# A change to a kernel

A Trainium2 kernel in Tile for eight cores. Each change is traced through the code before it is run; then its result is given, and at the end why.

## The inputs

From the reference program:

~~~python
kernel_name = 'mk_xattn_ffn_d2_seqx_r2_778531'
~~~

The reference program's inputs, by name, type and shape, before any split over the cores:

~~~text
x: bfloat16 [8, 512, 512]
ctx_768: bfloat16 [8, 512, 384]
L0_xattn_Wv: bfloat16 [256, 512]
L0_xattn_bv: bfloat16 [256]
L0_xattn_Wt: bfloat16 [256, 384]
L0_xattn_bt: bfloat16 [256]
L0_ffn_w1: bfloat16 [2048, 512]
L0_ffn_conv_w: bfloat16 [2048, 1, 3]
L0_ffn_conv_b: bfloat16 [2048]
L0_ffn_w2: bfloat16 [512, 2048]
L1_xattn_w_q: bfloat16 [512, 512]
L1_xattn_b_q: bfloat16 [512]
L1_xattn_w_k: bfloat16 [384, 512]
L1_xattn_b_k: bfloat16 [512]
L1_xattn_w_v: bfloat16 [384, 512]
L1_xattn_b_v: bfloat16 [512]
L1_xattn_w_o: bfloat16 [512, 512]
L1_xattn_b_o: bfloat16 [512]
L1_ffn_W_r: bfloat16 [512, 512]
L1_ffn_W_k: bfloat16 [512, 512]
L1_ffn_W_v: bfloat16 [512, 512]
L1_ffn_mu_r: bfloat16 [512]
L1_ffn_mu_k: bfloat16 [512]
~~~

## The kernel

This version passes the check below.

~~~python
from contextlib import ExitStack
from concourse import mybir
from concourse.masks import make_identity
F32 = mybir.dt.float32
BF16 = mybir.dt.bfloat16
U16 = mybir.dt.uint16
FP16 = mybir.dt.float16
ALU = mybir.AluOpType
ACT = mybir.ActivationFunctionType
AX = mybir.AxisListType
P = 128
GROUPS = [list(range(8))]
MAGIC = 12582912.0
EIGHT = ("core_a", "core_b", "hbm")
def input_shard_spec():
    return {
        "x": (EIGHT, None, None),
        "ctx_768": (EIGHT, None, None),
        "L0_ffn_w1": (EIGHT, None),
        "L0_ffn_w2": (None, EIGHT),
        "L1_ffn_W_r": (EIGHT, None),
        "L1_ffn_W_k": (EIGHT, None),
        "L1_ffn_W_v": (EIGHT, None),
    }
def kernel(tc, ins, outs):
    nc = tc.nc
    V, S, G, T = nc.vector, nc.scalar, nc.gpsimd, nc.tensor
    out = outs[0]
    with (
        tc.sbuf_pool(name="const", bufs=1) as cp,
        tc.sbuf_pool(name="work", bufs=2) as wp,
        tc.psum_pool(name="ps", bufs=1) as pp,
        ExitStack() as stack,
    ):
        def c(name, shape, dt=BF16):
            return cp.tile(shape, dt, name=name, tag=name)
        def w(name, shape, dt=BF16, bufs=2):
            return wp.tile(shape, dt, name=name, tag=name, bufs=bufs)
        def ca(name, shape, tag, dt=BF16):
            return cp.tile(shape, dt, name=name, tag=tag)
        def f512(name="f512"):
            return wp.tile([P, 512], F32, name=name, tag="f512", bufs=6)
        def one(shape, dt=F32):
            return pp.tile(shape, dt, name="one", tag="one", bufs=8)
        def send(cc, k, dst, src):
            return cc.remote_dma_broadcast_einops(dst, src, remote_sem=cc.sems[k], repeat="R p f -> S p R f")
        x_sb = ca("x_sb", [P, 4, 512], "x_sb")
        xr_ = ins["x"][0].rearrange("(i p) d -> p i d", p=P)
        nc.sync.dma_start(out=x_sb[:, 0:2, :], in_=xr_[:, 0:2, :])
        ctx = c("ctx", [P, 4, 384])
        nc.scalar.dma_start(out=ctx[:], in_=ins["ctx_768"][0].rearrange("(i p) d -> p i d", p=P))
        nc.sync.dma_start(out=x_sb[:, 2:4, :], in_=xr_[:, 2:4, :])
        Wt = c("Wt", [P, 2, 384])
        nc.scalar.dma_start(out=Wt[:], in_=ins["L0_xattn_Wt"][:, :].rearrange("(a p) d -> p a d", p=P))
        Wv = ca("Wv", [P, 2, 512], "Wv")
        nc.sync.dma_start(out=Wv[:], in_=ins["L0_xattn_Wv"][:, :].rearrange("(a p) d -> p a d", p=P))
        pro = ca("pro", [P, 4, 1024], "pro")
        w1s = pro[:, 0].rearrange("p (a d) -> p a d", a=2)
        nc.scalar.dma_start(out=w1s, in_=ins["L0_ffn_w1"][:, :].rearrange("(a p) d -> p a d", p=P))
        w2s = pro[:, 1].rearrange("p (a d) -> p a d", a=4)
        nc.sync.dma_start(out=w2s, in_=ins["L0_ffn_w2"][:, :].rearrange("(a p) h -> p a h", p=P))
        vecs0 = c("vecs0", [4, P])
        nc.gpsimd.dma_start(out=vecs0[0:2, :], in_=ins["L0_xattn_bv"][:].rearrange("(a p) -> a p", p=P))
        nc.gpsimd.dma_start(out=vecs0[2:4, :], in_=ins["L0_xattn_bt"][:].rearrange("(a p) -> a p", p=P))
        wrk = c("wrk", [P, 512])
        nc.scalar.dma_start(out=wrk[0:64, :], in_=ins["L1_ffn_W_r"][:, :])
        nc.sync.dma_start(out=wrk[64:128, :], in_=ins["L1_ffn_W_k"][:, :])
        wvv = c("wvv", [64, 512])
        nc.sync.dma_start(out=wvv[:], in_=ins["L1_ffn_W_v"][:, :])
        cw = c("cw", [16, 384])
        nc.sync.dma_start(out=cw[:], in_=ins["L0_ffn_conv_w"][:, :, :].rearrange("(a p) o j -> a (p o j)", p=P))
        wk = c("wk", [P, 3, 512])
        nc.sync.dma_start(out=wk[:], in_=ins["L1_xattn_w_k"][:, :].rearrange("(a p) d -> p a d", p=P))
        wvx = c("wvx", [P, 3, 512])
        nc.sync.dma_start(out=wvx[:], in_=ins["L1_xattn_w_v"][:, :].rearrange("(a p) d -> p a d", p=P))
        NV = 36
        vo = {}
        vecs = c("vecs", [NV, P])
        r0 = 0
        for nm, n in (("L0_ffn_conv_b", 16), ("L1_xattn_b_k", 4), ("L1_xattn_b_q", 4),
                      ("L1_xattn_b_v", 4), ("L1_ffn_mu_r", 4), ("L1_ffn_mu_k", 4)):
            nc.sync.dma_start(out=vecs[r0:r0 + n, :], in_=ins[nm][:].rearrange("(a p) -> a p", p=P))
            vo[nm] = r0
            r0 += n
        wq = c("wq", [P, 4, 512])
        nc.sync.dma_start(out=wq[:], in_=ins["L1_xattn_w_q"][:, :].rearrange("(a p) d -> p a d", p=P))
        wo = c("wo", [P, 4, 512])
        nc.sync.dma_start(out=wo[:], in_=ins["L1_xattn_w_o"][:, :].rearrange("(a p) d -> p a d", p=P))
        bo = c("bo", [P, 512])
        nc.sync.dma_start(out=bo[:], in_=ins["L1_xattn_b_o"][:].unsqueeze(0).to_broadcast([P, 512]))
        ident = c("ident", [P, P])
        make_identity(nc, ident[:])
        onesf = c("onesf", [P, P], F32)
        V.memset(onesf[:], 1.0)
        ones = c("ones", [P, P])
        V.memset(ones[:], 1.0)
        pick = c("pick", [P, 4, 32])
        G.memset(pick[:], 0.0)
        for g in range(4):
            G.memset(pick[:, g, :].rearrange("p (a b) -> p a b", b=4)[:, :, g:g + 1], 1.0)
        nhalf = c("nhalf", [P, 4], F32)
        G.memset(nhalf[:], -0.5)
        x3T = c("x3T", [P, 4, 514])
        G.memset(x3T[:, :, 0:2], 0.0)
        hsb = [ca(f"hs{k}", [P, 2, 514], f"hs{k}") for k in range(2)]
        for k in range(2):
            G.memset(hsb[k][:, :, 0:1], 0.0)
            G.memset(hsb[k][:, :, 513:514], 0.0)
        def col(nm, i):
            return vcol[:, vo[nm] + i:vo[nm] + i + 1]
        w12T = cp.tile([P, 16, 1024], BF16, name="w12T", tag="w12T")
        w1T = w12T[:, 0:8, :]
        w2T = w12T[:, 8:16, :]
        wffT = c("wffT", [P, 8, 768])
        totg = c("totg", [16, 8, 2], F32)
        wcc = stack.enter_context(tc.collective(replica_groups=GROUPS, shared_outs=[totg[:], w1T, w2T, wffT[:]], sems=4))
        def ev(eng, dst, src):
            if eng is S:
                S.copy(out=dst, in_=src)
            else:
                V.tensor_copy(dst, src)
        def normed(srcs):
            n = len(srcs)
            mv = w("mv", [P, 2, 2], F32, 6)
            for k, s in enumerate(srcs):
                st = w("bnst", [P, 6], F32, 4)
                V.bn_stats(out=st[:], in_=s)
                V.bn_aggr(out=mv[:, k, :], in_=st[:])
            rstd = w("rstd", [P, 2, 2], F32, 6)
            G.tensor_scalar(out=rstd[:, 1, 0:n], in0=mv[:, 0:n, 1], scalar1=1e-5, scalar2=None, op0=ALU.add)
            G.tensor_tensor(out=rstd[:, 0, 0:n], in0=rstd[:, 1, 0:n], in1=nhalf[:, 0:n], op=ALU.pow)
            xns = []
            for k, s in enumerate(srcs):
                xn = w("xn", [P, 512], BF16, 4)
                V.tensor_scalar(out=xn[:], in0=s, scalar1=mv[:, k, 0:1], scalar2=rstd[:, 0, k:k + 1], op0=ALU.subtract, op1=ALU.mult)
                xns.append(xn)
            return xns
        def flip(dst, srcs, nk, eng):
            n = len(srcs)
            ps = one([P, nk, n, P], BF16)
            for i, s in enumerate(srcs):
                for kt in range(nk):
                    T.transpose(ps[:, kt, i, :], s[:, kt * P:(kt + 1) * P], ident[:])
            ev(eng, dst, ps[:].rearrange("p k n f -> p k (n f)"))
        ctxT = c("ctxT", [P, 3, 512])
        xT = ca("xT", [P, 4, 512], "xT")
        WtT = ca("WtT", [P, 3, 256], "WtT")
        WvT = ca("WvT", [P, 4, 256], "WvT")
        pabs = c("pabs", [P, 2], F32)
        xn01 = normed([x_sb[:, i, :] for i in (0, 1)])
        xn23 = normed([x_sb[:, i, :] for i in (2, 3)])
        for k in range(2):
            junk = w("ta", [P, 1024], BF16, 3)
            S.activation(junk[:], pro[:, k], ACT.Abs, accum_out=pabs[:, k:k + 1])
        flip(ctxT[:, :, 0:256], [ctx[:, i, :] for i in (0, 1)], 3, V)
        flip(xT[:, :, 0:256], xn01, 4, S)
        flip(ctxT[:, :, 256:512], [ctx[:, i, :] for i in (2, 3)], 3, V)
        vps = one([P, 4], BF16)
        T.transpose(vps[:], vecs0[:], ident[0:4, 0:4])
        bvt = c("bvt", [P, 4], F32)
        V.tensor_copy(bvt[:], vps[:])
        flip(WtT[:], [Wt[:, a, :] for a in range(2)], 3, V)
        flip(xT[:, :, 256:512], xn23, 4, S)
        flip(WvT[:], [Wv[:, a, :] for a in range(2)], 4, V)
        ps = one([P, 2])
        T.matmul(ps[0:16, :], lhsT=onesf[:, 0:16], rhs=pabs[:], start=True, stop=True)
        tot = c("tot", [16, 2], F32)
        V.tensor_copy(tot[:], ps[0:16, :])
        inc0 = send(wcc, 3, totg[:], tot[:])
        wcc.wait_inc(wcc.sems[3], inc0, acquire=[totg[:]])
        w1raw = pro[:, 2]
        w2raw = pro[:, 3]
        ps = one([P, 4, 2, P], BF16)
        for kt in range(4):
            for a in range(2):
                T.transpose(ps[:, kt, a, :], w1s[:, a, kt * P:(kt + 1) * P], ident[:])
        S.copy(out=w1raw, in_=ps[:].rearrange("p k a f -> p (k a f)"))
        def project(dst, b0, wT, src, nk):
            y2 = w("ta", [P, 2, 512], BF16, 3)
            for m in range(2):
                ps = one([P, 512])
                for kt in range(nk):
                    T.matmul(ps[:], lhsT=wT[:, kt, m * P:(m + 1) * P], rhs=src[:, kt, :], start=kt == 0, stop=kt == nk - 1)
                bias = bvt[:, b0 + m:b0 + m + 1]
                V.tensor_scalar(out=dst[:, m, :], in0=ps[:], scalar1=bias, scalar2=None, op0=ALU.add)
                S.activation(y2[:, m, :], ps[:], ACT.Square, bias=bias)
            return y2
        def inv_norm(nm, y2):
            ps = one([P, 4])
            for i in range(4):
                for m in range(2):
                    T.matmul(ps[:, i:i + 1], lhsT=y2[:, m, i * P:(i + 1) * P], rhs=ones[:, 0:1], start=m == 0, stop=m == 1)
            ss = c(nm + "s", [P, 4], F32)
            V.tensor_scalar(out=ss[:], in0=ps[:], scalar1=1e-30, scalar2=None, op0=ALU.max)
            r = c(nm + "r", [P, 4], F32)
            G.tensor_tensor(out=r[:], in0=ss[:], in1=nhalf[:], op=ALU.pow)
            return ss, r
        tT = c("tT", [P, 2, 512])
        vT = c("vT", [P, 2, 512])
        t2 = project(tT, 2, WtT, ctxT, 3)
        v2 = project(vT, 0, WvT, xT, 4)
        ts_, rt = inv_norm("t", t2)
        vs_, rv = inv_norm("v", v2)
        rtp = one([P, 512])
        for i in range(4):
            dg = w("dgf", [P, P], F32, 4)
            V.tensor_scalar(out=dg[:], in0=ident[:], scalar1=rt[:, i:i + 1], scalar2=None, op0=ALU.mult)
            T.matmul(rtp[:, i * P:(i + 1) * P], lhsT=onesf[:], rhs=dg[:], start=True, stop=True)
        rts_ = ca("rts", [P, 512], "Wv", F32)
        S.copy(out=rts_[:], in_=rtp[:])
        si = c("si", [P, 4], F32)
        V.scalar_tensor_tensor(out=si[:], in0=vs_[:], scalar=1e8, in1=rv[:], op0=ALU.mult, op1=ALU.mult)
        tsum = c("tsum", [1, 2], F32)
        V.tensor_reduce(out=tsum[:], in_=totg[0:1].rearrange("p r f -> p f r"), axis=AX.X, op=ALU.add)
        ps = one([P, 2])
        T.matmul(ps[:], lhsT=onesf[0:1, :], rhs=tsum[:], start=True, stop=True)
        th = c("th", [P, 2], F32)
        V.tensor_scalar(out=th[:], in0=ps[:], scalar1=0.5 / (2048 * 512), scalar2=0.5e-5, op0=ALU.mult, op1=ALU.max)
        nth = c("nth", [P, 2], F32)
        V.tensor_scalar(out=nth[:], in0=th[:], scalar1=-1.0, scalar2=None, op0=ALU.mult)
        mean = c("mean", [P, 2], F32)
        V.tensor_scalar(out=mean[:], in0=th[:], scalar1=2.0, scalar2=None, op0=ALU.mult)
        def ternary(k, flat):
            ta = w("ta", [P, 1024], BF16, 3)
            tb = w("ta", [P, 1024], BF16, 3)
            V.tensor_scalar(out=ta[:], in0=flat, scalar1=th[:, k:k + 1], scalar2=None, op0=ALU.is_gt)
            V.tensor_scalar(out=tb[:], in0=flat, scalar1=nth[:, k:k + 1], scalar2=None, op0=ALU.is_lt)
            t = pro[:, k]
            V.tensor_tensor(out=t, in0=ta[:], in1=tb[:], op=ALU.subtract)
            return t
        inc1 = send(wcc, 0, w1T, ternary(0, w1raw))
        x1 = c("x1", [P, 4, 512], F32)
        xqT = ca("xqT", [P, 4, 512], "xqT")
        sm = c("sm", [P, 4, 8], F32)
        psds = []
        for i in range(4):
            ps = one([P, 512])
            for m in range(2):
                T.matmul(ps[:], lhsT=vT[:, m, i * P:(i + 1) * P], rhs=tT[:, m, :], start=m == 0, stop=m == 1)
            psds.append(ps)
        ps = one([P, NV], BF16)
        T.transpose(ps[:], vecs[:], ident[0:NV, 0:NV])
        vcol = c("vcol", [P, NV], F32)
        V.tensor_copy(vcol[:], ps[:])
        ps = one([P, 3, 16], BF16)
        for j in range(3):
            T.transpose(ps[:, j, :], cw[:].rearrange("a (p j) -> a p j", j=3)[:, :, j], ident[0:16, 0:16])
        cwc = c("cwc", [P, 16, 3])
        V.tensor_copy(cwc[:], ps[:].rearrange("p j m -> p m j"))
        kT = c("kT", [P, 4, 512])
        vat = c("vat", [P, 4, 512])
        def key_value(i):
            ps = one([P, 512])
            for kt in range(3):
                T.matmul(ps[:], lhsT=wk[:, kt, i * P:(i + 1) * P], rhs=ctxT[:, kt, :], start=kt == 0, stop=kt == 2)
            S.activation(kT[:, i, :], ps[:], ACT.Identity, bias=col("L1_xattn_b_k", i))
            ps = one([P, 512])
            for kt in range(3):
                T.matmul(ps[:], lhsT=ctxT[:, kt, i * P:(i + 1) * P], rhs=wvx[:, kt, :], start=kt == 0, stop=kt == 2)
            S.copy(out=vat[:, i, :], in_=ps[:])
        ds = []
        for i in range(4):
            A = f512()
            V.scalar_tensor_tensor(out=A[:], in0=rts_[:], scalar=si[:, i:i + 1], in1=psds[i][:], op0=ALU.min, op1=ALU.mult)
            V.scalar_tensor_tensor(out=x1[:, i, :], in0=A[:], scalar=rv[:, i:i + 1], in1=x_sb[:, i, :], op0=ALU.mult, op1=ALU.add, accum_out=sm[:, i, 0:1])
            V.tensor_scalar(out=sm[:, i, 1:2], in0=sm[:, i, 0:1], scalar1=-1.0 / 512, scalar2=None, op0=ALU.mult)
            d = f512()
            ds.append(d)
            S.activation(d[:], x1[:, i, :], ACT.Identity, bias=sm[:, i, 1:2])
            jk = w("jk", [P, 512])
            S.activation(jk[:], d[:], ACT.Square, accum_out=sm[:, i, 2:3])
            key_value(i)
            if i % 2 == 1:
                pr = slice(i - 1, i + 1)
                G.tensor_scalar(out=sm[:, pr, 3], in0=sm[:, pr, 2], scalar1=1.0 / 512, scalar2=1e-5, op0=ALU.mult, op1=ALU.add)
                G.tensor_tensor(out=sm[:, pr, 3], in0=sm[:, pr, 3], in1=nhalf[:, 0:2], op=ALU.pow)
        for pr in range(2):
            tl = (pr * 2, pr * 2 + 1)
            lo, hi = tl[0], tl[1] + 1
            for i in tl:
                V.tensor_reduce(out=sm[:, i, 4:5], in_=ds[i][:], axis=AX.X, op=ALU.max, apply_absolute_value=True)
            r_ = sm[:, lo:hi, 3]
            V.tensor_tensor(out=sm[:, lo:hi, 5], in0=sm[:, lo:hi, 4], in1=r_, op=ALU.mult)
            V.tensor_scalar(out=sm[:, lo:hi, 5], in0=sm[:, lo:hi, 5], scalar1=1e-5, scalar2=1.0 / 127.0, op0=ALU.max, op1=ALU.mult)
            V.reciprocal(out=sm[:, lo:hi, 6], in_=sm[:, lo:hi, 5])
            V.tensor_tensor(out=sm[:, lo:hi, 7], in0=sm[:, lo:hi, 6], in1=r_, op=ALU.mult)
            xqs = []
            for i in tl:
                d = ds[i]
                V.tensor_scalar(out=d[:], in0=d[:], scalar1=sm[:, i, 7:8], scalar2=MAGIC, op0=ALU.mult, op1=ALU.add)
                xq = w("xn", [P, 512], BF16, 4)
                V.tensor_scalar(out=xq[:], in0=d[:], scalar1=MAGIC, scalar2=sm[:, i, 5:6], op0=ALU.subtract, op1=ALU.mult)
                xqs.append(xq)
            flip(xqT[:, :, lo * P:hi * P], xqs, 4, S)
        ps = one([P, 2, 4, P], BF16)
        for hh in range(2):
            for a in range(4):
                T.transpose(ps[:, hh, a, :], w2s[:, a, hh * P:(hh + 1) * P], ident[:])
        S.copy(out=w2raw, in_=ps[:].rearrange("p k a f -> p (k a f)"))
        inc2 = send(wcc, 1, w2T, ternary(1, w2raw))
        cws = c("cws", [P, 16, 3], F32)
        V.tensor_scalar(out=cws[:], in0=cwc[:], scalar1=mean[:, 0:1], scalar2=None, op0=ALU.mult)
        PEC = (0, 3, 5, 6, 7)
        diag = ca("diag", [P, 2 * len(PEC), 3, P], "diag")
        for k, mp in enumerate(PEC):
            m = mp * 2
            G.tensor_tensor(out=diag[:, 2 * k:2 * k + 2], in0=ident[:].unsqueeze(1).unsqueeze(1).to_broadcast([P, 2, 3, P]),
                            in1=cwc[:, m:m + 2, :].unsqueeze(3).to_broadcast([P, 2, 3, P]), op=ALU.mult)
        wcc.wait_inc(wcc.sems[0], inc1, acquire=[w1T])
        hsil = ca("hsil", [P, 16, 512], "hsil")
        hmax = c("hmax", [P, 2, 512])
        def silu_max(mp, a, src, **kw):
            m = mp * 2 + a
            S.activation(hsil[:, m, :], src, ACT.Silu, **kw)
            single = mp >= 6
            if not single and a == 0:
                return
            lo = m if single else m - 1
            n = m + 1 - lo
            ab = hmax if mp == 0 else w("ta", [P, 2, 512], BF16, 3)
            V.tensor_scalar(out=ab[:, 0:n].bitcast(U16), in0=hsil[:, lo:m + 1, :].bitcast(U16), scalar1=0x7FFF, scalar2=None, op0=ALU.bitwise_and)
            if mp > 0:
                V.tensor_tensor(out=hmax[:, 0:n], in0=hmax[:, 0:n], in1=ab[:, 0:n], op=ALU.max)
            if mp == 5:
                V.tensor_tensor(out=hmax[:, 0, :], in0=hmax[:, 0, :], in1=hmax[:, 1, :], op=ALU.max)
        for mp in range(8):
            ps = []
            for a in range(2):
                ps.append(one([P, 512]))
                for kt in range(4):
                    T.matmul(ps[a][:], lhsT=w1T[:, mp, kt * 256 + a * P:kt * 256 + (a + 1) * P], rhs=xqT[:, kt, :], start=kt == 0, stop=kt == 3)
            if mp in PEC:
                k = PEC.index(mp)
                hs = hsb[k % 2]
                for a in range(2):
                    S.activation(hs[:, a, 1:513], ps[a][:], ACT.Identity, scale=mean[:, 0:1])
                for a in range(2):
                    pc = one([P, 512])
                    for j in range(3):
                        T.matmul(pc[:], lhsT=diag[:, 2 * k + a, j, :], rhs=hs[:, a, j:j + 512], start=j == 0, stop=j == 2)
                    silu_max(mp, a, pc[:], bias=col("L0_ffn_conv_b", mp * 2 + a))
            else:
                ys = []
                for a in range(2):
                    m = mp * 2 + a
                    y = f512()
                    S.activation(y[:], ps[a][:], ACT.Identity, scale=cws[:, m, 1:2], bias=col("L0_ffn_conv_b", m))
                    V.scalar_tensor_tensor(out=y[:, 1:512], in0=ps[a][:, 0:511], scalar=cws[:, m, 0:1], in1=y[:, 1:512], op0=ALU.mult, op1=ALU.add)
                    V.scalar_tensor_tensor(out=y[:, 0:511], in0=ps[a][:, 1:512], scalar=cws[:, m, 2:3], in1=y[:, 0:511], op0=ALU.mult, op1=ALU.add)
                    ys.append(y)
                for a in range(2):
                    silu_max(mp, a, ys[a][:])
        wffr = c("wffr", [P, 4, 192])
        ps = one([P, 4, 256], BF16)
        for kt in range(4):
            T.transpose(ps[:, kt, 0:P], wrk[:, kt * P:(kt + 1) * P], ident[:])
            T.transpose(ps[:, kt, P:P + 64], wvv[:, kt * P:(kt + 1) * P], ident[0:64, 0:64])
        S.copy(out=wffr[:, :, 0:P], in_=ps[:, :, 0:P])
        S.activation(wffr[:, :, P:192], ps[:, :, P:192], ACT.Copy, scale=0.5)
        inc3 = send(wcc, 2, wffT[:], wffr[:].rearrange("p a d -> p (a d)"))
        wcc.wait_inc(wcc.sems[1], inc2, acquire=[w2T])
        wcc.wait_inc(wcc.sems[2], inc3, acquire=[wffT[:]])
        stack.close()
        wf = wffT[:].rearrange("p r (k q f) -> p r k q f", k=4, q=3)
        wkf = c("wkf", [P, 4, 512])
        for kt in range(4):
            G.tensor_copy(wkf[:, kt, :].rearrange("p (r f) -> p r f", r=8), wf[:, :, kt, 1, :])
        ps = one([P, 4, P], BF16)
        for i in range(4):
            T.transpose(ps[:, i, :], hmax[:, 0, i * P:(i + 1) * P], ident[:])
        hm = w("hm", [P, 4], F32)
        V.tensor_reduce(out=hm[:], in_=ps[:], axis=AX.X, op=ALU.max)
        V.tensor_scalar(out=hm[:], in0=hm[:], scalar1=1e-5, scalar2=1.0 / 127.0, op0=ALU.max, op1=ALU.mult)
        hscb = w("hscb", [P, 4])
        with nc.allow_low_precision("scale row is applied in bf16 and inverted from the same value"):
            V.reciprocal(out=hscb[:], in_=hm[:])
        ps = one([P, 512])
        for i in range(4):
            dg = w("dg", [P, P], BF16, 4)
            V.tensor_scalar(out=dg[:], in0=ident[:], scalar1=hscb[:, i:i + 1], scalar2=None, op0=ALU.mult)
            T.matmul(ps[:, i * P:(i + 1) * P], lhsT=ones[:], rhs=dg[:], start=True, stop=True)
        hrow = c("hrow", [P, 512])
        S.copy(out=hrow[:], in_=ps[:])
        hinv = w("hinv", [P, 4], F32)
        V.reciprocal(out=hinv[:], in_=hscb[:])
        V.tensor_scalar(out=hinv[:], in0=hinv[:], scalar1=mean[:, 1:2], scalar2=None, op0=ALU.mult)
        hq = hsil
        for m in range(16):
            h16 = w("h16", [P, 512], FP16)
            V.tensor_tensor(out=h16[:], in0=hsil[:, m, :], in1=hrow[:], op=ALU.mult)
            V.tensor_scalar(out=hq[:, m, :], in0=h16[:], scalar1=MAGIC, scalar2=MAGIC, op0=ALU.add, op1=ALU.subtract)
        bvb = ca("bvb", [P, 6, P], "WtT")
        for g in range(4):
            G.tensor_copy(bvb[:, g, :], col("L1_xattn_b_v", g).to_broadcast([P, P]))
        ps = one([P, 512])
        for g in range(4):
            T.matmul(ps[:], lhsT=bvb[:, g, :], rhs=wo[:, g, :], start=g == 0, stop=g == 3)
        bof = ca("bof", [P, 512], "WvT", F32)
        V.tensor_tensor(out=bof[:], in0=ps[:], in1=bo[:], op=ALU.add)
        x2b = ca("x2b", [P, 4, 512], "pro", F32)
        x2T = ca("x2T", [P, 4, 512], "xT")
        qT = ca("qT", [P, 4, 512], "xqT")
        oT = ca("oT", [P, 4, 512], "x_sb")
        sc = 1.0 / float(32.0 ** 0.5)
        def down(ch):
            pd = [one([P, 512]) for _ in range(2)]
            def part(lo, hi):
                for m in range(lo, hi):
                    for ii in range(2):
                        i = ch * 2 + ii
                        T.matmul(pd[ii][:], lhsT=hq[:, m, i * P:(i + 1) * P], rhs=w2T[:, m // 2, (m % 2) * 512:(m % 2 + 1) * 512], start=m == 0, stop=m == 15)
            return pd, part
        def stages_q(ch, pd, ae):
            cs = slice(ch * 256, ch * 256 + 256)
            tl = (ch * 2, ch * 2 + 1)
            st = {}
            def s0():
                for ii, i in enumerate(tl):
                    V.scalar_tensor_tensor(out=x1[:, i, :], in0=pd[ii][:], scalar=hinv[:, i:i + 1], in1=x1[:, i, :], op0=ALU.mult, op1=ALU.add)
                st["xn"] = normed([x1[:, i, :] for i in tl])
            def s1():
                flip(x2T[:, :, cs], st["xn"], 4, ae)
                for i in tl:
                    G.tensor_tensor(out=x2b[:, i, :], in0=x1[:, i, :], in1=bof[:], op=ALU.add)
            def s2(mm):
                ps = one([P, 2, 256])
                for a in range(2):
                    for kt in range(4):
                        T.matmul(ps[:, a, :], lhsT=wq[:, kt, (mm * 2 + a) * P:(mm * 2 + a + 1) * P], rhs=x2T[:, kt, cs], start=kt == 0, stop=kt == 3)
                for a in range(2):
                    if ae is S and a == 0:
                        S.activation(qT[:, mm * 2 + a, cs], ps[:, a, :], ACT.Identity, bias=col("L1_xattn_b_q", mm * 2 + a))
                    else:
                        V.tensor_scalar(out=qT[:, mm * 2 + a, cs], in0=ps[:, a, :], scalar1=col("L1_xattn_b_q", mm * 2 + a), scalar2=None, op0=ALU.add)
            return [s0, s1, lambda: s2(0), lambda: s2(1)]
        difs = [ca(f"dif{k}", [P, 1028], f"hs{k}") for k in range(2)]
        ous = ca("ous", [P, 30 * 64], "diag", F32)
        def attention(t0, n, fill, pooled):
            cs = slice(t0, t0 + n)
            nb = 512 // n
            sets = [(g, kp) for g in range(4) for kp in range(4 // nb)]
            def scores(s):
                g, kp = sets[s]
                pss = [one([P, nb, n]) for _ in range(4)]
                for b in range(nb):
                    kt = kp * nb + b
                    for j in range(4):
                        T.matmul(pss[j][:, b, :], lhsT=kT[j * 32:(j + 1) * 32, g, kt * P:(kt + 1) * P], rhs=qT[j * 32:(j + 1) * 32, g, cs], start=True, stop=True)
                return pss
            if pooled:
                psum = one([P, n])
                oU = []
            nxt = scores(0)
            for s, (g, kp) in enumerate(sets):
                if kp == 0:
                    po = one([P, 2, 256])
                    last = {}
                    pts = {}
                for j in range(4):
                    pt = w("pt", [P, nb, n], BF16, 14)
                    S.activation(pt[:], nxt[j][:], ACT.Exp, scale=sc)
                    for b in range(nb):
                        pts[kp * nb + b, j] = pt[:, b, :]
                if s + 1 < len(sets):
                    nxt = scores(s + 1)
                for b in range(nb):
                    kt = kp * nb + b
                    for j in range(4):
                        hd = (g * 4 + j) * 32
                        last[j] = T.matmul(po[j * 32:(j + 1) * 32, 0, 0:n], lhsT=vat[:, kt, hd:hd + 32], rhs=pts[kt, j], start=kt == 0, stop=kt == 3)
                if pooled:
                    for b in range(nb):
                        kt = kp * nb + b
                        for j in range(4):
                            T.matmul(psum[j * 32:(j + 1) * 32, :], lhsT=pick[:, g, :], rhs=pts[kt, j], start=g == 0 and kt == 0, stop=g == 3 and kt == 3)
                    if kp == 4 // nb - 1:
                        u = ous[:, t0 * 4 + g * n:t0 * 4 + (g + 1) * n]
                        S.copy(out=u, in_=po[:, 0, 0:n])
                        oU.append(u)
                elif kp == 4 // nb - 1:
                    for kt in range(4):
                        for j in range(4):
                            mm = T.matmul(po[j * 32:(j + 1) * 32, 1, 0:n], lhsT=ones[:, 0:32], rhs=pts[kt, j], start=kt == 0, stop=kt == 3)
                            if kt == 0:
                                tc.add_manual_dep(mm.ins, last[j].ins.name, mybir.DependencyInfo(mybir.DependencyClass.NoSync, mybir.DependencyReason.DATA), reason="one accumulation group at a time in a bank")
                    rs_ = w("rs", [P, 256], F32)
                    V.reciprocal(out=rs_[:, 0:n], in_=po[:, 1, 0:n])
                    V.tensor_tensor(out=oT[:, g, cs], in0=po[:, 0, 0:n], in1=rs_[:, 0:n], op=ALU.mult)
                if fill:
                    fill.pop(0)()
            if pooled:
                rc = w("rs", [P, 256], F32)
                V.reciprocal(out=rc[:, 0:n], in_=psum[:])
                for g in range(4):
                    rb = w("rb", [P, 256], F32)
                    V.stream_shuffle(out=rb[:, 0:n], in_=rc[:, 0:n], mask=[g] * 32)
                    V.tensor_tensor(out=oT[:, g, cs], in0=oU[g], in1=rb[:, 0:n], op=ALU.mult)
        x3 = x1
        late = ca("late", [P, 16, 512], "hsil")
        xrT, xkT, kact = (late[:, 4 * k:4 * k + 4, :] for k in range(3))
        fin = late[:, 12:16, :].rearrange("p i d -> p (i d)")
        allf = cp.tile([P, 16384], BF16, name="allf", tag="w12T")
        def stages_tail(t0, n, hot):
            cs = slice(t0, t0 + n)
            tl = range(t0 // P, (t0 + n) // P)
            cur, prev = x3T[:, :, 2 + t0:2 + t0 + n], x3T[:, :, 1 + t0:1 + t0 + n]
            st = {}
            def s0():
                pss = []
                for i in tl:
                    ps = one([P, 512])
                    for g in range(4):
                        T.matmul(ps[:], lhsT=oT[:, g, i * P:(i + 1) * P], rhs=wo[:, g, :], start=g == 0, stop=g == 3)
                    pss.append(ps)
                for i, ps in zip(tl, pss):
                    V.tensor_tensor(out=x3[:, i, :], in0=ps[:], in1=x2b[:, i, :], op=ALU.add)
                st["xn"] = normed([x3[:, i, :] for i in tl])
            def s1():
                flip(cur, st["xn"], 4, S)
                dif = difs[0 if hot and t0 == 384 else 1 if hot else 0][:, 0:4 * n].rearrange("p (k f) -> p k f", k=4)
                (V if hot else G).tensor_tensor(out=dif, in0=cur, in1=prev, op=ALU.subtract)
                for kt in range(4):
                    V.scalar_tensor_tensor(out=xkT[:, kt, cs], in0=dif[:, kt, :], scalar=col("L1_ffn_mu_k", kt), in1=prev[:, kt, :], op0=ALU.mult, op1=ALU.add)
                if hot:
                    for kt in range(4):
                        V.scalar_tensor_tensor(out=xrT[:, kt, cs], in0=dif[:, kt, :], scalar=col("L1_ffn_mu_r", kt), in1=prev[:, kt, :], op0=ALU.mult, op1=ALU.add)
                else:
                    G.tensor_tensor(out=dif, in0=dif, in1=vcol[:, vo["L1_ffn_mu_r"]:vo["L1_ffn_mu_r"] + 4].unsqueeze(2).to_broadcast([P, 4, n]), op=ALU.mult)
                    G.tensor_tensor(out=xrT[:, :, cs], in0=dif, in1=prev, op=ALU.add)
            mb = 512 // n
            def s2():
                for mm in range(4 // mb):
                    ps = one([P, mb, n])
                    for a in range(mb):
                        for kt in range(4):
                            T.matmul(ps[:, a, :], lhsT=wkf[:, kt, (mm * mb + a) * P:(mm * mb + a + 1) * P], rhs=xkT[:, kt, cs], start=kt == 0, stop=kt == 3)
                    kr = w("kr", [P, mb, n])
                    if hot:
                        S.activation(kr[:], ps[:], ACT.Relu)
                    else:
                        V.tensor_scalar(out=kr[:], in0=ps[:], scalar1=0.0, scalar2=None, op0=ALU.max)
                    (V if hot else G).tensor_tensor(out=kact[:, mm * mb:(mm + 1) * mb, cs], in0=kr[:], in1=kr[:], op=ALU.mult)
            def s3():
                st["r"] = []
                for i in tl:
                    ps = one([P, 512])
                    for kt in range(4):
                        T.matmul(ps[:], lhsT=xrT[:, kt, i * P:(i + 1) * P], rhs=wf[:, :, kt, 0, :], start=kt == 0, stop=kt == 3)
                    rt_ = f512()
                    S.activation(rt_[:], ps[:], ACT.Tanh, scale=0.5)
                    st["r"].append(rt_)
            def s4():
                for i, rt_ in zip(tl, st["r"]):
                    ps = one([P, 512])
                    for kt in range(4):
                        T.matmul(ps[:], lhsT=kact[:, kt, i * P:(i + 1) * P], rhs=wf[:, :, kt, 2, :], start=kt == 0, stop=kt == 3)
                    V.scalar_tensor_tensor(out=rt_[:], in0=rt_[:], scalar=1.0, in1=ps[:], op0=ALU.add, op1=ALU.mult)
                    (V if hot else G).tensor_tensor(out=fin[:, i * 512:(i + 1) * 512], in0=rt_[:], in1=x3[:, i, :], op=ALU.add)
            return [s0, s1, s2, s3, s4]
        chunks = ((0, 256), (256, 128), (384, 128))
        fcc = [None]
        incs = {}
        def slot(k):
            t0, n = chunks[k]
            return allf[:, t0 * 32:(t0 + n) * 32].rearrange("p (r f) -> p r f", r=8)
        def put(k):
            t0, n = chunks[k]
            if fcc[0] is None:
                fcc[0] = stack.enter_context(tc.collective(replica_groups=GROUPS, shared_outs=[slot(j) for j in range(len(chunks))], sems=len(chunks)))
            incs[k] = send(fcc[0], k, slot(k), fin[:, t0 * 4:(t0 + n) * 4])
        def get(k):
            t0, n = chunks[k]
            fcc[0].wait_inc(fcc[0].sems[k], incs[k], acquire=[slot(k)])
            for i in range(n // P):
                nc.sync.dma_start(out=out[:, t0 + i * P:t0 + (i + 1) * P, :].rearrange("r p d -> p r d"), in_=slot(k).rearrange("p r (i d) -> p r i d", d=512)[:, :, i, :])
        def nop():
            pass
        pd0, part0 = down(0)
        part0(0, 16)
        q0 = stages_q(0, pd0, S)
        q0[0]()
        pd1, part1 = down(1)
        part1(0, 9)
        for f in q0[1:]:
            f()
        q1 = stages_q(1, pd1, S)
        attention(*chunks[0], [lambda: part1(9, 13), lambda: (part1(13, 16), q1[0]()), nop, q1[1], q1[2], q1[3]], True)
        f0 = stages_tail(*chunks[0], False)
        f1 = stages_tail(*chunks[1], True)
        f2 = stages_tail(*chunks[2], True)
        attention(*chunks[1], f0[0:1] + [nop] + f0[1:2], True)
        attention(*chunks[2], [*f0[2:4], lambda: (f0[4](), f1[0](), put(0)), f1[1]], False)
        get(0)
        f1[2]()
        f2[0]()
        f1[3]()
        f1[4]()
        put(1)
        for f in f2[1:]:
            f()
        put(2)
        get(1)
        get(2)
        stack.close()
~~~

## The check

Each version is built for the chip and then run in the instruction-level simulator with its race detector on. The run must end, and the outputs must be finite and agree with the reference within bounds. A version can fail by a data race, a semaphore race, a deadlock, NaN or inf, wrong values, a read of memory that it has not written, or a refusal by the build. The simulator fills memory that was never written with NaN and refuses most reads of bytes that still belong to an earlier tile. Tile gives a tile its slot at its first write; tiles of one tag take their slots in the order in which the code first writes them, while other ready work may be reordered; a deadlock over slots is found when the kernel is built. The race detector takes semaphore waits and drains, with what follows from them, as order. Queue order serves between TensorE's matmuls and transposes, except in the row-tile case below; on another engine it does not order a compute instruction's write after an earlier compute instruction's read, whatever the distance. It also counts as data races, when nothing orders them, two engines on one PSUM bank and 32-partition quadrant, reads included; two matmuls from different row tiles of one tiling mode into one bank and quadrant; and two Pool instructions in which different Q7 cores both read or both write the same 16 partitions, the cores being counted from each operand's start partition. A wait on an engine's compute instruction covers its earlier compute instructions. Most reads of SBUF or PSUM bytes last written under another tensor's name are refused, padding included.

## Change 1, to the kernel above

~~~diff
--- before.py
+++ after.py
@@ -11,6 +11,7 @@
 P = 128
 GROUPS = [list(range(8))]
 MAGIC = 12582912.0
+LIMIT = 60.0
 EIGHT = ("core_a", "core_b", "hbm")
 def input_shard_spec():
     return {
@@ -98,6 +99,10 @@
         G.memset(pick[:], 0.0)
         for g in range(4):
             G.memset(pick[:, g, :].rearrange("p (a b) -> p a b", b=4)[:, :, g:g + 1], 1.0)
+        blk = c("blk", [P, 4, 16])
+        G.memset(blk[:], 0.0)
+        for j in range(4):
+            G.memset(blk[j * 32:(j + 1) * 32].rearrange("p g h -> p (g h)")[:, j::20], 1.0)
         nhalf = c("nhalf", [P, 4], F32)
         G.memset(nhalf[:], -0.5)
         x3T = c("x3T", [P, 4, 514])
@@ -433,6 +438,18 @@
                     else:
                         V.tensor_scalar(out=qT[:, mm * 2 + a, cs], in0=ps[:, a, :], scalar1=col("L1_xattn_b_q", mm * 2 + a), scalar2=None, op0=ALU.add)
             return [s0, s1, lambda: s2(0), lambda: s2(1)]
+        nmax = c("nmax", [16, 3], F32)
+        def norms(k, src, n):
+            ps = one([16, 512])
+            for g in range(4):
+                sq = w("jk", [P, 512])
+                G.tensor_tensor(out=sq[:, 0:n], in0=src[:, g, :], in1=src[:, g, :], op=ALU.mult)
+                T.matmul(ps[:, 0:n], lhsT=blk[:, g, :], rhs=sq[:, 0:n], start=g == 0, stop=g == 3)
+            V.tensor_reduce(out=nmax[:, k:k + 1], in_=ps[:, 0:n], axis=AX.X, op=ALU.max)
+        def unsafe():
+            V.tensor_tensor(out=nmax[:, 0:1], in0=nmax[:, 0:1], in1=nmax[:, 1:2], op=ALU.max)
+            V.tensor_tensor(out=nmax[:, 0:1], in0=nmax[:, 0:1], in1=nmax[:, 2:3], op=ALU.mult)
+            V.tensor_scalar(out=flag[:], in0=nmax[:, 0:1], scalar1=(LIMIT / sc) ** 2, scalar2=None, op0=ALU.is_gt)
         difs = [ca(f"dif{k}", [P, 1028], f"hs{k}") for k in range(2)]
         ous = ca("ous", [P, 30 * 64], "diag", F32)
         def attention(t0, n, fill, pooled):
@@ -495,6 +512,29 @@
                     rb = w("rb", [P, 256], F32)
                     V.stream_shuffle(out=rb[:, 0:n], in_=rc[:, 0:n], mask=[g] * 32)
                     V.tensor_tensor(out=oT[:, g, cs], in0=oU[g], in1=rb[:, 0:n], op=ALU.mult)
+        def safe_attention():
+            for i in range(4):
+                ts = slice(i * P, i * P + P)
+                for g in range(4):
+                    po = one([P, P])
+                    for j in range(4):
+                        hp = slice(j * 32, j * 32 + 32)
+                        ps = one([P, 512])
+                        T.matmul(ps[:], lhsT=qT[hp, g, ts], rhs=kT[hp, g, :], start=True, stop=True)
+                        mx = w("mx", [P, 4], F32)
+                        V.tensor_reduce(out=mx[:, 0:1], in_=ps[:], axis=AX.X, op=ALU.max)
+                        V.tensor_scalar(out=mx[:, 1:2], in0=mx[:, 0:1], scalar1=-sc, scalar2=None, op0=ALU.mult)
+                        pn = w("pt", [P, 512], BF16, 14)
+                        S.activation(pn[:], ps[:], ACT.Exp, scale=sc, bias=mx[:, 1:2], accum_out=mx[:, 2:3])
+                        V.reciprocal(out=mx[:, 3:4], in_=mx[:, 2:3])
+                        pm = w("pt", [P, 512], BF16, 14)
+                        V.tensor_scalar(out=pm[:], in0=pn[:], scalar1=mx[:, 3:4], scalar2=None, op0=ALU.mult)
+                        pT = w("pt", [P, 4, P], BF16, 14)
+                        flip(pT[:], [pm[:]], 4, V)
+                        hd = (g * 4 + j) * 32
+                        for kt in range(4):
+                            T.matmul(po[hp, :], lhsT=vat[:, kt, hd:hd + 32], rhs=pT[:, kt, :], start=kt == 0, stop=kt == 3)
+                    V.tensor_copy(oT[:, g, ts], po[:])
         x3 = x1
         late = ca("late", [P, 16, 512], "hsil")
         xrT, xkT, kact = (late[:, 4 * k:4 * k + 4, :] for k in range(3))
@@ -560,13 +600,17 @@
         chunks = ((0, 256), (256, 128), (384, 128))
         fcc = [None]
         incs = {}
+        flag = c("flag", [16, 1], F32)
+        flags = c("flags", [16, 8, 1], F32)
         def slot(k):
             t0, n = chunks[k]
             return allf[:, t0 * 32:(t0 + n) * 32].rearrange("p (r f) -> p r f", r=8)
-        def put(k):
+        def put(k, with_flag=False):
             t0, n = chunks[k]
             if fcc[0] is None:
-                fcc[0] = stack.enter_context(tc.collective(replica_groups=GROUPS, shared_outs=[slot(j) for j in range(len(chunks))], sems=len(chunks)))
+                fcc[0] = stack.enter_context(tc.collective(replica_groups=GROUPS, shared_outs=[flags[:]] * with_flag + [slot(j) for j in range(len(chunks))], sems=len(chunks) + with_flag))
+                if with_flag:
+                    incs["flag"] = send(fcc[0], len(chunks), flags[:], flag[:])
             incs[k] = send(fcc[0], k, slot(k), fin[:, t0 * 4:(t0 + n) * 4])
         def get(k):
             t0, n = chunks[k]
@@ -575,6 +619,7 @@
                 nc.sync.dma_start(out=out[:, t0 + i * P:t0 + (i + 1) * P, :].rearrange("r p d -> p r d"), in_=slot(k).rearrange("p r (i d) -> p r i d", d=512)[:, :, i, :])
         def nop():
             pass
+        norms(2, kT, 512)
         pd0, part0 = down(0)
         part0(0, 16)
         q0 = stages_q(0, pd0, S)
@@ -588,8 +633,8 @@
         f0 = stages_tail(*chunks[0], False)
         f1 = stages_tail(*chunks[1], True)
         f2 = stages_tail(*chunks[2], True)
-        attention(*chunks[1], f0[0:1] + [nop] + f0[1:2], True)
-        attention(*chunks[2], [*f0[2:4], lambda: (f0[4](), f1[0](), put(0)), f1[1]], False)
+        attention(*chunks[1], f0[0:1] + [lambda: norms(0, qT[:, :, 0:256], 256)] + f0[1:2] + [lambda: (norms(1, qT[:, :, 256:512], 256), unsafe())], True)
+        attention(*chunks[2], [*f0[2:4], lambda: (f0[4](), f1[0](), put(0, 1)), f1[1]], False)
         get(0)
         f1[2]()
         f2[0]()
@@ -599,6 +644,24 @@
         for f in f2[1:]:
             f()
         put(2)
+        fcc[0].wait_inc(fcc[0].sems[3], incs["flag"], acquire=[flags[:]])
+        fs = c("fs", [16, 1], F32)
+        V.tensor_reduce(out=fs[:], in_=flags[:], axis=AX.XY, op=ALU.add)
+        ps = one([1, 1])
+        T.matmul(ps[:], lhsT=fs[:], rhs=onesf[0:16, 0:1], start=True, stop=True)
+        fi = c("fi", [1, 1], mybir.dt.int32)
+        V.tensor_copy(fi[:], ps[:])
         get(1)
         get(2)
         stack.close()
+        redo = nc.values_load(fi[0:1, 0:1], min_val=0, max_val=128)
+        with tc.If(redo > 0):
+            safe_attention()
+            fcc[0] = None
+            for k, ch in enumerate(chunks):
+                for f in stages_tail(*ch, False):
+                    f()
+                put(k)
+            for k in range(len(chunks)):
+                get(k)
+            stack.close()
~~~

### Trace

1. Hunks in order.
 - `LIMIT = 60.0`: a Python constant.
 - `blk` [128,4,16] BF16: a full memset on the Pool engine, then four Pool memsets on 32-partition slices.
 - `nmax` [16,3], `norms`, `unsafe`: Pool squares into tag "jk", matmuls into tag "one", Vector max.
 - `safe_attention`: reads `qT`, `kT`, `vat`; uses "one", "mx", "pt"; writes `oT`.
 - `flag`, `flags`; `put` gains a shared output and semaphore 3.
 - `norms(2, kT, 512)` before `down(0)`; two fill entries in attention chunk 1; `put(0, 1)`.
 - The end: wait on semaphore 3, `fs`, a [1,1] matmul, `fi`, `values_load`, and a `tc.If` that redoes attention and tail.

2. Indices of `blk`. `[:, j::20]` over 64 columns gives j, 20+j, 40+j, 60+j. For j=3 the last is 63, inside. Column 20+j is g=1, h=4+j, so h = 4g+j, the head number. The selector is correct and all 64 columns are written first by the full memset.

3. Cores for those memsets. `G.memset(blk[:], 0.0)` starts at partition 0, so core 2 writes partitions 32-47 and core 6 writes 96-111. With cores counted from the operand's start, `blk[32:64]` puts core 0 on 32-47 and core 1 on 48-63; `blk[96:128]` puts core 0 on 96-111. Every printed compute operand on `G` in the old code starts at partition 0 (`pick[:]`, `nhalf[:]`, `x3T[:, ...]`, `sm[:, ...]`), so core k always met its own 16 partitions. These are the first offset ones.

4. Is there a wait between them? From `blk[:]` to `blk[32:64]` there is a write-after-write on one tile, which dependency tracking sees and may turn into a wait. The next lines are `G.memset(nhalf[:], -0.5)` and `G.memset(x3T[:, :, 0:2], 0.0)`: other tiles, no shared bytes, no dependency on `blk`. In `nhalf`, core 2 writes 32-47 and core 6 writes 96-111, just after core 0 wrote those partitions for j=1 and j=3. The Trainium skill's GPSIMD reference states that consecutive Pool instructions are not a barrier between the cores. No printed line puts a semaphore between the j=3 memset and `nhalf`. The check's rule is on the 16 partitions, not on equal bytes, and this pair meets it. Reordering by the scheduler would only choose another full-width Pool neighbour.

5. Is `norms` sound? `sq` is full width, `blk[:, g, :]` gives M=16, K=128, and `ps` [16,512] fp32 is one bank. `start=g == 0` to `stop=g == 3` is one group. Pool reads SBUF only. `norms(0)` reads `qT[:, :, 0:256]`, written by q0; `norms(1)` reads 256:512, written by `q1[2]`, `q1[3]`, popped as entries 5 and 6 of chunk 0's eight sets. Chunk 1 has four sets, so all four fill entries run, and `unsafe` follows `norms(1)`. Column 2 comes from `norms(2, kT, 512)`.

6. Could the added PSUM tile lock the eight "one" slots? In chunk 1, four scores, the next four, one `po`, one `psum` pass through; score tiles free after their Exp. The norm tile frees after its reduce, which waits for nothing later in tag order. No cycle.

7. Semaphores of the second collective. `sems=len(chunks) + with_flag` is 4; chunks use 0, 1, 2 and the flag uses 3. `wait_inc(fcc[0].sems[3], incs["flag"], acquire=[flags[:]])` matches. `flag` is written in chunk 1, before `put(0, 1)` in chunk 2. Shapes [16,1] to [16,8,1] follow the `tot`/`totg` pattern.

8. Space, with 32-byte rounding. Const tags before: 161,408 bytes. Work tags before (f512 12,288; pt 14,336; ta 6,144; xn 4,096; the rest 14,016): 50,880. Sum 212,288. Added: blk 128, nmax, flag, flags, fs, fi 32 each, mx 64, which is 352. New sum 212,640 against 208 KiB = 212,992: it fits by 352 bytes.

9. The end. `fs` [16,1] against `onesf[0:16, 0:1]` gives [1,1]; the copy to int32 feeds `values_load` with range 0 to 128, and 8 cores × 16 heads is 128. All cores sum the same eight flags, so they branch alike. Which values arise is input-dependent; the threshold (60·5.66)² is about 115,000, likely not reached.

10. The If body. In `safe_attention` the four row tiles write separate `ps` tiles, so separate banks; `po[hp, :]` uses K=128 with one column quadrant each. `x2b`, `wkf`, `wf`, `kT`, `vat`, `qT` keep their tags. `put(k)` opens a three-semaphore collective since `fcc[0] = None`. How the builder treats a collective inside an If is not printed.

11. Weighing. Arithmetic, slots, space and the flag exchange close. What stays open is step 4: offset Pool memsets beside full-width Pool memsets with no dependency, met early and on the path always executed. Only a wait inserted by the builder for this hazard would save it, and no printed line shows one. The If body carries a smaller risk of a build refusal. The forecast is a data race between Pool instructions around `blk`.

Verdict before the run: it fails with a data race (chance of passing: 32 in 100).

### Result

The version passed the check.

## Why change 1 passed

A near version was refused by the build:

~~~text
ValueError: Not enough space for pool "work" with 51.75 kb per partition, max_allocated=0 in MemoryType.SB. There was 49.9375 kb per partition left
Pool allocated at kernel.py:38
~~~

From that version to this one:

~~~diff
--- before.py
+++ after.py
@@ -443,5 +443,5 @@
             ps = one([16, 512])
             for g in range(4):
-                sq = w("sq", [P, 512])
+                sq = w("jk", [P, 512])
                 G.tensor_tensor(out=sq[:, 0:n], in0=src[:, g, :], in1=src[:, g, :], op=ALU.mult)
                 T.matmul(ps[:, 0:n], lhsT=blk[:, g, :], rhs=sq[:, 0:n], start=g == 0, stop=g == 3)
~~~

The tightest place was SBUF space. The near version asked for 51.75 kb for pool "work" with 49.9375 kb left. Its own tag `w("sq", [P, 512])` costs 512 × 2 bytes × 2 slots = 2048 bytes, or 2 kb. `sq = w("jk", [P, 512])` adds none, because "jk" already has two slots of that shape. The pool then needs 49.75 kb and fits with 0.1875 kb, or 192 bytes.

Sharing is sound. The earlier user, `jk = w("jk", [P, 512])`, is a discard target for `S.activation(jk[:], d[:], ACT.Square, ...)`; only its `accum_out` is kept. Those writes stand before `norms(2, kT, 512)` in tag order. Each `sq` is written over `[:, 0:n]` and read over the same range by one matmul, after which its slot is free.

The flag is covered too. `acquire=[flags[:]]` makes the later `V.tensor_reduce` over `flags` wait for the count. `wait_inc` itself holds no engine.

No Pool race was reported around `blk`. Tile generates the semaphores, so it likely ordered these memsets; the printed code does not show the waits. The `tc.If` arm was built. Whether the simulator entered it is not shown; its numerical result is likely not run.

The trace in hindsight. Step 4 went wrong. It took "No printed line puts a semaphore between the j=3 memset and `nhalf`" as evidence that none exists. In this kernel's Tile source no waits of this kind are written; Tile emits them, so their absence from the source shows nothing. The core shift found in step 3 is real, and so is the hazard on trn2. What was assumed is that nothing orders the neighbours.

Step 8 reached the right verdict on space, but its margin is off. Its work total, 50,880 + 64 = 50,944 bytes, equals the 49.75 kb implied by the message. The builder left 51,136 bytes rather than the step's 51,296, so the margin is 192 bytes, not 352. The missing 160 bytes are not located in the printed lines. The step also never named the reuse of "jk" as what keeps the sum inside the limit.

To carry over. When a change adds scratch tiles to a nearly full SBUF, add up the pool in bytes and check whether a new tile reuses an existing tag whose earlier contents are dead. In Tile code outside `tile_critical`, do not infer a Pool race merely from there being no wait in the source.
